# A change to a kernel

A Trainium2 kernel in raw Bass. Each change is traced through the code before it is run; then its result is given, and at the end why.

## The inputs

From the reference program:

~~~python
kernel_name = 'mk_adaln_d2_jaxref_r8_d7b011'
~~~

The reference program's inputs, by name, type and shape:

~~~text
L0_attn_x: float32 [4, 512, 256]
L0_attn_qkv_w: float32 [256, 6144]
L0_attn_qkv_b: float32 [6144]
L0_attn_out_w: float32 [2048, 256]
L0_attn_out_b: float32 [256]
L0_ffn_amp_w: float32 [256, 256]
L0_ffn_amp_b: float32 [256]
L0_ffn_ph_w: float32 [256, 256]
L0_ffn_ph_b: float32 [256]
L0_ffn_ent_w: float32 [2, 256, 1024]
L0_ffn_ent_b: float32 [2, 1024]
L0_ffn_ent_pw: float32 [2, 1024, 256]
L0_ffn_ent_pb: float32 [2, 256]
L0_ffn_path_w: float32 [2, 2, 256, 256]
L0_ffn_path_b: float32 [2, 2, 256]
L0_ffn_phase: float32 [2, 2, 256]
L0_ffn_ln3_g: float32 [2, 256]
L0_ffn_ln3_b: float32 [2, 256]
L0_ffn_ln4_g: float32 [2, 256]
L0_ffn_ln4_b: float32 [2, 256]
L0_c: float32 [4, 256]
L0_wmod: float32 [256, 1536]
L1_attn_w_qkv: float32 [768, 256]
L1_attn_b_qkv: float32 [768]
L1_attn_w_out: float32 [256, 256]
L1_attn_b_out: float32 [256]
L1_ffn_lut: float32 [16]
L1_ffn_gate_idx: int32 [688, 256]
L1_ffn_up_idx: int32 [688, 256]
L1_ffn_down_idx: int32 [256, 688]
L1_c: float32 [4, 256]
L1_wmod: float32 [256, 1536]
~~~

## The kernel

This version passes the check below. Parts that the changes do not touch are left out, as marked.

~~~python
import concourse.bass as bass
from concourse import mybir
F32 = mybir.dt.float32
F16 = mybir.dt.float16
I32 = mybir.dt.int32
ALU = mybir.AluOpType
ACT = mybir.ActivationFunctionType
AX = mybir.AxisListType
ds = bass.ds
P = 128
B, S, D = 4, 512, 256
KT = D // P
TB = S // P
NT = B * TB
H = 16
HD = 128
QKW, VW = 2 * H * HD, H * HD
LE, PWN, EW = 2, 2, 1024
EC = EW // P
# ... lines 20 to 23 left out
IDXW = 2 * KT * INTER + IC * D
EPS = 1e-5
WS = 16.0
PS = 16.0
MASKED = 1e30
VALUE_UNITS = B * H
# ... lines 30 to 36 left out
C_ENTB = C_B1 + 3 * KT
NCOL = C_ENTB + LE * EC
R_OUTB, R_ENTPB, R_PATHB, R_PHASE, R_LN4G, R_LN4B, R_BOUT = 0, 1, 3, 7, 11, 12, 13
# ... lines 40 to 46 left out
class Kit:
# ... lines 48 to 50 left out
    def sem(self, name):
        self.n += 1
        return self.nc.alloc_semaphore(name)
# ... lines 54 to 56 left out
        return self.nc.alloc_sbuf_tensor_at(name, shape, dt, offset=offset)
def wait_apart(e, sem, value, passed):
    e.wait_ge(sem, value)
    if not isinstance(value, int):
        e.sem_inc(passed, 1)
def split3(pe, out, pairs, **kw):
# ... lines 63 to 65 left out
    for i, (a, b) in enumerate(terms):
        ins = pe.matmul(out, a, b, start=(i == 0), stop=(i == len(terms) - 1), **kw)
    return ins
def build(nc, A, upto=9):
# ... lines 70 to 74 left out
    def place(name, shape, dt, at=None):
# ... lines 76 to 82 left out
        assert at + n <= nc.sbuf_usable_end, (name, at + n)
# ... lines 84 to 91 left out
    x = new("x", [P, NT, D], F32)
    hT_hi = new("hT_hi", [P, KT, B * S], F16)
    hT_lo = new("hT_lo", [P, KT, B * S], F16)
    cols = new("cols", [P, NCOL], F32)
# ... lines 96 to 98 left out
    mhalf = new("mhalf", [P, NT], F32)
    stats = new("stats", [P, NT, 6], F32)
    mean = new("mean", [P, NT], F32)
    half_var = new("half_var", [P, 4, NT], F32)
    vareps = new("vareps", [P, NT], F32)
    rstd = new("rstd", [P, NT], F32)
# ... lines 105 to 109 left out
    BIG = region(128 * 1024)
    DEC = region(2 * IDXW * 2)
    WORK = region(21 * 1024)
    end = cur[0]
    assert end <= nc.sbuf_usable_end, end - nc.sbuf_usable_end
    def layout(start):
        p = [start]
        def f(name, shape, dt):
            t, _, p[0] = place(name, shape, dt, p[0])
            return t
        f.pos = p
        return f
# ... lines 122 to 129 stand in the diff
    v_lo = big0("v_lo", [P, TB, VW], F16)
    STAGE = big0.pos[0]
    stg = layout(STAGE)
    NSTAGE = 4
    stage = [stg(f"stage{i}", [P, KT * CHUNK], F32) for i in range(NSTAGE)]
    decoded = layout(DEC)
    wdec_hi = decoded("wdec_hi", [P, IDXW], F16)
    wdec_lo = decoded("wdec_lo", [P, IDXW], F16)
    idx32 = layout(DEC)("idx32", [P, IDXW], I32)
    wk0 = layout(WORK)
# ... lines 140 to 154 left out
    assert wk0.pos[0] <= end, wk0.pos[0] - end
    before = layout(DEC)
    xq0 = [before(f"xq0_{i}", [P, TB, D], F32) for i in range(2)]
    wkm = layout(WORK)
# ... lines 159 to 166 left out
    assert wkm.pos[0] <= end, wkm.pos[0] - end
    bank = [nc.alloc_psum_tensor(f"bank{i}", [P, 512], F32) for i in range(8)]
    gate_rows = nc.dram_tensor("gate_rows", [2 * 2 * B * KT, P], F32, kind="Internal").ap()
    SA, CA, GA, SB, CB, GB = (KT * i for i in range(6))
    s_passed = k.sem("waits_passed")
    def load_gate(sp, layer, which, sem):
        r0 = (layer * 2 + which) * B * KT
        src = gate_rows[r0:r0 + B * KT, :].rearrange("r d -> (r d)")
        return sp.dma_start(gate[:], bass.AP(tensor=src.tensor, offset=src.offset, ap=[[0, P], [1, B * D]])
                            ).then_inc(sem, 16)
    class LayerNorm:
        def __init__(self, tag, xq, tq, banks, layer, scale, shift):
            self.xq, self.tq, self.banks = xq, tq, banks
            self.layer, self.scale, self.shift = layer, scale, shift
            self.stats, self.vareps, self.rstd, self.xn, self.turned, self.tmp, self.hi, self.lo = (
                k.sem(f"{tag}_{n}") for n in ("stats", "vareps", "rstd", "xn", "turned", "modulated", "hi", "lo"))
        def free_slots(self, v):
            v.sem_inc(self.turned, 2 * KT)
            v.sem_inc(self.tmp, KT)
# ... lines 186 to 189 left out
        def normalise(self, v, b0):
            for sl in range(2):
                b = 2 * b0 + sl
                for t in range(TB):
                    v.bn_stats(stats[:, b * TB + t, :], x[:, b * TB + t, :]).then_inc(self.stats, 1)
                v.wait_ge(self.stats, (TB + 5) * b + TB)
                combine_stats(v, self.stats, b, (TB + 5) * b + TB, EPS).then_inc(self.vareps, 1)
            for sl in range(2):
                b = 2 * b0 + sl
                v.wait_ge(self.rstd, b + 1)
                v.wait_ge(self.turned, KT * b + KT)
                for t in range(TB):
                    v.tensor_scalar(self.xq[sl][:, t, :], x[:, b * TB + t, :], mean[:, ds(b * TB + t, 1)],
                                    rstd[:, ds(b * TB + t, 1)], ALU.subtract, ALU.mult).then_inc(self.xn, 1)
        def modulate(self, v, b0):
            for sl in range(2):
                b = 2 * b0 + sl
                for c in range(KT):
                    v.wait_ge(self.turned, 2 * KT + KT * b + c + 1)
                    v.wait_ge(self.lo, KT * b + c + 1)
                    v.tensor_scalar(self.tq[sl][:, c, :], self.banks[c][:, :],
                                    modT[:, self.layer, self.scale + c, ds(b, 1)],
                                    modT[:, self.layer, self.shift + c, ds(b, 1)], ALU.mult, ALU.add
                                    ).then_inc(self.tmp, 1)
# ... lines 214 to 229 left out
        def scalar(self, act, b0):
            for sl in range(2):
                b = 2 * b0 + sl
                for c in range(KT):
                    act.wait_ge(self.tmp, KT + KT * b + c + 1)
                    act.activation(hT_hi[:, c, ds(b * S, S)], self.tq[sl][:, c, :], ACT.Copy).then_inc(self.hi, 1)
        def tensor(self, pe, b0):
            for sl in range(2):
                b = 2 * b0 + sl
                for c in range(KT):
                    pe.wait_ge(self.tmp, KT * b + c + 1)
                    for t in range(TB):
                        if c == 0:
                            pe.wait_ge(self.xn, b * TB + t + 1)
                        ins = pe.transpose(self.banks[c][:, t * P:(t + 1) * P],
                                           self.xq[sl][:, t, c * P:(c + 1) * P], ident[:, :])
                    ins.then_inc(self.turned, 1)
        def wait_parts(self, pe, b):
            pe.wait_ge(self.lo, 2 * KT + KT * b + KT)
    def combine_stats(v, sem, b, done, eps, negative=None):
# ... lines 250 to 253 left out
        v.tensor_tensor(dif, even_mean, odd_mean, ALU.subtract).then_inc(sem, 1)
        v.tensor_tensor(tot, even_mean, odd_mean, ALU.add).then_inc(sem, 1)
        v.scalar_tensor_tensor(m2, even_m2, D * eps, odd_m2, ALU.add, ALU.add).then_inc(sem, 1)
        v.wait_ge(sem, done + 2)
        out, half = (mean, 0.5) if negative is None else (negative, -0.5)
        v.tensor_scalar(out[:, tiles], tot, half, None, ALU.mult).then_inc(sem, 1)
        v.scalar_tensor_tensor(dd, dif, 0.25, dif, ALU.mult, ALU.mult).then_inc(sem, 1)
        v.wait_ge(sem, done + 5)
        return v.scalar_tensor_tensor(vareps[:, tiles], m2, 1.0 / D, dd, ALU.mult, ALU.add)
    s_x, s_cols, s_c, s_wmod = (k.sem(n) for n in ("x_in", "cols_in", "c_in", "wmod_in"))
    s_slp = k.sem("slopes_in")
    s_stage = [k.sem(f"stage_in{i}") for i in range(NSTAGE)]
    s_whi, s_wlo = k.sem("w_hi"), k.sem("w_lo")
    s_idx, s_lut, s_mread = k.sem("idx_in"), k.sem("lut_in"), k.sem("mod_group_read")
    s_const, s_sig, s_sil, s_modp, s_mod, s_gcol, s_gturn, s_grow, s_gout = (
        k.sem(n) for n in ("consts", "sigmoid", "silu", "mod_psum", "mod_done", "gate_cols", "gate_turned",
                           "gate_row", "gate_out"))
    s_vmm, s_vhi, s_vlo = (k.sem(n) for n in ("v_mm", "v_hi_done", "v_lo_done"))
# ... lines 272 to 284 left out
    with nc.Block() as block:
        @block.sync
        def _(sp):
            sp.dma_start(cT[:], A["cT"]).then_inc(s_c, 16)
            sp.dma_start(x[:], A["x"]).then_inc(s_x, 16)
            sp.dma_start(wmod[:], A["wmod"][:, 0]).then_inc(s_wmod, 16)
            for i, (src, c, hi, lo, sign) in enumerate(chunks):
# ... lines 292 to 295 left out
                if i == NSTAGE + 1:
                    sp.wait_ge(s_modp, 2)
                    sp.dma_start(wmod[:], A["wmod"][:, 1]).then_inc(s_wmod, 16)
# ... lines 299 to 323 left out
        def chunk_parts(e, i):
            src, c, hi, lo, sign = chunks[i]
            if e is nc.scalar:
                e.wait_ge(s_stage[i % NSTAGE], 16 * (i // NSTAGE + 1))
                e.activation(chunk_view(hi, c), stage_view(i, hi), ACT.Copy, scale=sign * WS).then_inc(s_whi, 1)
# ... lines 329 to 337 left out
        def _(act):
            act.preload_act_table(ACT.Exp)
            act.wait_ge(s_c, 16)
            act.activation(sig[:], cT[:], ACT.Exp, scale=-1.0).then_inc(s_sig, 1)
# ... lines 342 to 354 left out
        def _(pe):
            def modulation(i):
# ... lines 357 to 360 left out
                for j in tiles:
                    for c in range(KT):
                        ins = pe.matmul(bank[4 + i % 2][:, j * B:(j + 1) * B], wmod[:, c, j * P:(j + 1) * P],
                                        sil[:, (layer * KT + c) * B:(layer * KT + c + 1) * B],
                                        start=(c == 0), stop=(c == KT - 1))
                ins.then_inc(s_modp, 1)
# ... lines 367 to 372 left out
            for u, (g, tt) in enumerate(first_values):
# ... lines 374 to 381 left out
                if u >= 4:
                    pe.wait_ge(s_vlo, u - 3)
# ... lines 384 to 389 left out
        def _(v):
            v.wait_ge(s_sig, 1)
            v.tensor_scalar(sig[:], sig[:], 1.0, None, ALU.add).then_inc(s_sig, 1)
# ... lines 393 to 396 left out
            def modulation(i, done):
# ... lines 398 to 403 left out
                for j in (CA, CB):
                    if j in tiles:
                        v.wait_ge(s_mod, done)
                        v.tensor_scalar(modT[:, layer, j:j + KT, :], modT[:, layer, j:j + KT, :], 1.0, None,
                                        ALU.add).then_inc(s_mod, 1)
# ... lines 409 to 423 left out
            def gates(done):
# ... lines 425 to 433 left out
                v.scalar_tensor_tensor(gcol[:], gsgn[:], -1.0, gcol[:], ALU.add, ALU.mult).then_inc(s_mod, 1)
# ... lines 435 to 437 left out
                v.scalar_tensor_tensor(gcol[:], gsgn[:], -1.0, gcol[:], ALU.add, ALU.mult).then_inc(s_gcol, 1)
                return done + 3
            for i in range(VCH, len(chunks)):
# ... lines 441 to 444 left out
                for u in (2 * (i - VCH), 2 * (i - VCH) + 1):
                    g, tt = first_values[u]
                    v.wait_ge(s_vhi, u + 1)
                    v.tensor_tensor(v_lo[:, tt, g * 512:(g + 1) * 512], vring[u % 4][:, :],
                                    v_hi[:, tt, g * 512:(g + 1) * 512], ALU.subtract).then_inc(s_vlo, 1)
# ... lines 450 to 455 left out
    if upto == 0:
        s_dbg = k.sem("dbg")
        with nc.Block() as block:
            @block.sync
            def _(sp):
                sp.dma_start(A["dbg16"].rearrange("p (a n) -> p a n", a=4)[:, 0:2, :], hT_hi[:]).then_inc(s_dbg, 16)
                sp.dma_start(A["dbg16"].rearrange("p (a n) -> p a n", a=4)[:, 2:4, :], hT_lo[:]).then_inc(s_dbg, 16)
                sp.dma_start(A["out"], x[:]).then_inc(s_dbg, 16)
                sp.dma_start(A["dbg"], gate[:]).then_inc(s_dbg, 16)
# ... lines 465 to 469 left out
    st1 = layout(STAGE)
    bcol = st1("bcol", [P, 3 * H], F32)
    idx16 = st1("idx16", [P, IDXW], F16)
    onehot = st1("onehot", [P, 2, DCHUNK], F16)
# ... lines 474 to 479 stand in the diff
        k.sem(n) for n in ("q_mm", "q_hi_done", "q_lo_done", "k_mm",
                           "k_hi_done", "k_lo_done"))
    (s_alibi, s_scored, s_masked, s_exp, s_inv, s_norm, s_turned, s_pthi, s_ptlo) = (
        k.sem(n) for n in ("alibi_ready", "scored", "masked", "exp_done", "sum_inverse", "normalised",
                           "prob_turned", "pt_hi_done", "pt_lo_done"))
    s_cmm, s_chi, s_clo, s_omm, s_oread, s_xadd = (
        k.sem(n) for n in ("ctx_mm", "ctx_hi_done", "ctx_lo_done", "out_mm", "out_read", "x_added"))
# ... lines 487 to 505 left out
    def run_steps(e, step):
# ... lines 507 to 514 left out
        with e.Fori(0, B - 1) as b:
            with e.Fori(1, 4) as g:
# ... lines 517 to 520 left out
        with e.Fori(1, 3) as g:
# ... lines 522 to 531 left out
    with nc.Block() as block:
        @block.sync
        def _(sp):
# ... lines 535 to 540 stand in the diff
                   allow_small_or_imprecise_dtypes=True).then_inc(s_dist, 1)
            g.wait_ge(s_dist, 1)
            g.affine_select(out=dist[:], in_=dist[:], pattern=[[-1, S]], compare_op=ALU.is_ge, fill=MASKED,
                            base=S - P, channel_multiplier=1).then_inc(s_dist, 1)
            g.tensor_scalar(slopes[:], slopes[:], WS * WS, 1.0, ALU.mult, ALU.mult).then_inc(s_dist, 1)
# ... lines 546 to 553 left out
            def step(n, s, nxt_b, nxt_h, prev_h, boundary, b, last=False, **_):
# ... lines 555 to 562 left out
                if boundary:
                    xb = x[:, ds(TB * (b - 1), TB), :]
                    for t in range(TB):
# ... lines 566 to 568 left out
                        g.tensor_tensor(xt, xt, gob[:, b - 1, :], ALU.add).then_inc(s_xadd, 1)
                    g.wait_ge(s_oread, 2 * b)
                    wait_apart(g, s_xadd, 5 * (b - 1) + TB, s_passed)
                    g.tensor_tensor(xb, xb, osum[:], ALU.add).then_inc(s_xadd, 1)
            run_steps(g, step)
        @block.scalar
        def _(act):
            act.preload_act_table(ACT.Exp)
            act.wait_ge(s_bcol, 3)
            def value_parts(tt, g, u):
                act.wait_ge(s_vmm, u + 1)
                return lambda bk: act.activation(v_hi[:, tt, ds(g * 512, 512)], bk[:, :], ACT.Copy
# ... lines 581 to 591 left out
            act.activation(idx16[:], idx32[:], ACT.Copy).then_inc(s_idx, 1)
# ... lines 593 to 617 left out
        def _(v):
            v.tensor_scalar(bcol[:, 0:H], cols[:, C_QKVB:C_QKVB + H], -WS, None, ALU.mult).then_inc(s_bcol, 1)
# ... lines 620 to 624 left out
            def value_lo(tt, g, u, bk):
                v.wait_ge(s_vhi, u + 1)
                v.tensor_tensor(v_lo[:, tt, ds(g * 512, 512)], bk[:, :], v_hi[:, tt, ds(g * 512, 512)],
                                ALU.subtract).then_inc(s_vlo, 1)
# ... lines 629 to 639 left out
            v.tensor_scalar(lutb[:, 0, :], lutb[:, 0, :], WS, None, ALU.mult).then_inc(s_lut, 1)
# ... lines 641 to 659 left out
            def decode_add(n, m, part, r):
                if not (isinstance(m, int) and m == FIRST):
                    w = weights(part, r)
                    v.wait_ge(s_dec, 4 * n - 8 + 2)
                    v.tensor_tensor(w, w, onehot[:, part, :], ALU.add).then_inc(s_dec, 1)
            def step(n, s, nxt_b, nxt_h, prev_h, values, tt, boundary, b, m, last=False, **_):
# ... lines 666 to 676 left out
                if prev_h is not None:
                    v.wait_ge(s_chi, n)
                    v.scalar_tensor_tensor(ctx_lo[:], pr[0][:, :], bcol[:, ds(2 * H + prev_h, 1)], ctx_hi[:],
                                           ALU.add, ALU.subtract).then_inc(s_clo, 1)
# ... lines 681 to 708 left out
        def _(pe):
# ... lines 710 to 720 left out
            def step(n, s, nxt_b, nxt_h, prev_h, values, tt, boundary, out_first, b, no_values, last=False, **_):
# ... lines 722 to 725 left out
                def turn(u):
                    o = 0
                    for j in PT_UNITS[u]:
                        for t in range(j, TB):
                            ins = pe.transpose(turned_bank[u][:, o:o + P],
                                               prob[:, SOFF[t] + j * P:SOFF[t] + (j + 1) * P], ident[:, :])
                            o += P
                    ins.then_inc(s_turned, 1)
# ... lines 734 to 742 left out
                if prev_h is not None:
# ... lines 744 to 746 left out
                    for j in range(TB):
                        o, w = JOFF[j], (TB - j) * P
                        for vp, pp in ((v_hi, pt_hi), (v_hi, pt_lo), (v_lo, pt_hi)):
                            terms.append((j, vp[:, j, ds(col, HD)], pp[:, o:o + w]))
                    for i, (j, a, p_) in enumerate(terms):
                        ins = pe.matmul(pr[0][:, j * P:512], a, p_, start=(i == 0), stop=(i == len(terms) - 1))
                    ins.then_inc(s_cmm, 1)
# ... lines 754 to 761 left out
                if not last:
# ... lines 763 to 767 left out
                    if values is not None:
                        pe.wait_ge(s_vlo, n + 13)
                    turn(2)
                if prev_h is not None:
                    if out_first and not isinstance(n, int):
                        pe.wait_ge(s_oread, 2 * b)
                    for t in range(TB):
                        for i, (ch, wh) in enumerate(((ctx_hi, wo_hi), (ctx_hi, wo_lo), (ctx_lo, wo_hi))):
                            ins = pe.matmul(oa[t // 2][:, (t % 2) * D:(t % 2 + 1) * D], ch[:, t * P:(t + 1) * P],
                                            wh[:, prev_h, :], start=(out_first and t % 2 == 0 and i == 0),
                                            stop=False, skip_group_check=True)
                    ins.then_inc(s_omm, 1)
            run_steps(pe, step)
    def dump_x():
        s_dbg = k.sem("dbg")
        with nc.Block() as block:
            @block.sync
            def _(sp):
                sp.dma_start(A["out"], x[:]).then_inc(s_dbg, 16)
                sp.wait_ge(s_dbg, 16)
# ... lines 788 to 803 stand in the diff
    brow_hi = b2("brow_hi", [1, 4, D], F16)
    brow_lo = b2("brow_lo", [1, 4, D], F16)
    gg = b2("gg", [P, B, D], F32)
    NSL = 3
# ... lines 808 to 822 stand in the diff
    (s_wrap, s_sin, s_gg, s_xb, s_h, s_hhi, s_hlo, s_mm, s_st, s_ve, s_rs, s_xn, s_tn, s_fin, s_xb2) = (
        k.sem(n) for n in ("wrapped", "sine", "gate_ln4", "x_bias", "h_new", "h_hi", "h_lo", "stage_mm",
                           "stage_stats", "stage_vareps", "stage_rstd", "stage_xn", "stage_turned",
                           "stage_gated", "x_stage_added"))
    SQRT2 = 2.0 ** 0.5
    TWO_PI = 6.283185
# ... lines 829 to 835 stand in the diff
        first()
        with e.Fori(0, LAST // NSL) as i:
            for s in range(NSL):
                body(NSL * i + s, s)
        last()
# ... lines 841 to 863 stand in the diff
            for b in range(B):
                gb_ = gate[:, b * D:(b + 1) * D]
                g.tensor_tensor(gb_, gb_, b4, ALU.mult).then_inc(s_gg, 1)
            g.wait_ge(s_gg, 2 * B)
            g.wait_ge(ln1.xn, NT)
            with g.Fori(0, B) as b:
                for t in range(TB):
                    xt = x[:, b * TB + t, :]
                    g.tensor_tensor(xt, xt, gate[:, ds(b * D, D)], ALU.add).then_inc(s_xb, 1)
            with g.Fori(0, B) as b:
# ... lines 874 to 877 left out
            def inverse(kk):
# ... lines 879 to 882 left out
                g.tensor_tensor(nmr[:, tiles], nmean[:, tiles], rstd[:, tiles], ALU.mult).then_inc(s_rs, 1)
# ... lines 884 to 893 left out
            def add_x(b):
                xb = x[:, b * TB:(b + 1) * TB, :]
                g.wait_ge(s_fin, b + 1)
                g.tensor_tensor(xb, xb, xnq[(LAST + b) % NSL][:], ALU.add).then_inc(s_xb2, 1)
            def last():
                g.wait_ge(s_xb, NT)
                inverse(NU - 2)
                inverse(NU - 1)
                for b in range(B):
                    add_x(b)
            units(g, first, body, last)
# ... lines 905 to 915 stand in the diff
                    for f in range(KT):
                        act.wait_ge(s_z, 4 * b + 2 * w + f + 1)
                        bc = (C_AMPB, C_PHB)[w] + f
                        act.activation((sigm, tanh)[w][:, f, ds(b * S, S)], bank[2 * w + f][:, :],
                                       (ACT.Sigmoid, ACT.Tanh)[w], bias=cols[:, bc:bc + 1], scale=1.0 / WS
                                       ).then_inc(s_act2, 1)
            def weight_hi(i):
                act.wait_ge(s_wp, i + 1)
                act.activation(wst_hi[:, ORDER[i], :, :], wst[:], ACT.Copy, scale=WS).then_inc(s_whi2, 1)
            z_act(0)
# ... lines 926 to 933 stand in the diff
                act.activation(tanh[:, :, ds(b * S, S)], tanh[:, :, ds(b * S, S)], ACT.Sin, scale=PI_
                               ).then_inc(s_sin, 1)
            def sine_hi(b):
                act.wait_ge(s_h, KT * b + KT)
                for c in range(KT):
                    act.activation(hT_hi[:, c, ds(b * S, S)], sigm[:, c, ds(b * S, S)], ACT.Copy
                                   ).then_inc(s_hhi, 1)
            sine(0)
            with act.Fori(1, B) as b:
# ... lines 943 to 949 stand in the diff
                act.wait_ge(s_tn, KT * kk + KT)
                for t in range(TB):
                    col = ds((kk % B) * TB + t, 1)
                    act.activation(xnq[s][:, t, :], bank[2 * s + t // 2][:, (t % 2) * D:(t % 2 + 1) * D],
                                   ACT.Identity, bias=nmr[:, col], scale=rstd[:, col]).then_inc(s_xn, 1)
            def first():
                normalise(0, 0)
                normalise(1, 1)
            def body(j, s):
                b = j % B
                for c in range(KT):
                    act.wait_ge(s_h, KT * (B + j) + c + 1)
                    act.activation(hT_hi[:, c, ds(b * S, S)], hq[s][:, c, :], ACT.Copy).then_inc(s_hhi, 1)
                normalise(j + 2, (s + 2) % NSL)
            def last():
                normalise(NU - 2, (NU - 2) % NSL)
# ... lines 966 to 968 left out
                for t in range(TB):
                    col = (B - 1) * TB + t
                    act.activation(xnq[s][:, t, :], bank[2 * s + t // 2][:, (t % 2) * D:(t % 2 + 1) * D],
                                   ACT.Identity, bias=nmr[:, col:col + 1], scale=rstd[:, col:col + 1]
# ... lines 973 to 975 left out
        def _(pe):
            def z(b):
                ln1.wait_parts(pe, b)
                for w in range(2):
                    for f in range(KT):
                        pe.wait_ge(s_act2, 4 * b + 2 * w + f + 1)
                        split3(pe, bank[2 * w + f][:, :],
# ... lines 983 to 1007 stand in the diff
                for t in range(TB):
                    if t % 2 == 0:
                        pe.wait_ge(s_xn, TB * kk + t + 2)
# ... lines 1011 to 1018 left out
                    for br in (brow_hi, brow_lo):
                        terms.append((ones16[:, :], br[:, ds(st, 1), :].rearrange("p a d -> p (a d)")))
                    for i, (a, w) in enumerate(terms):
# ... lines 1022 to 1028 stand in the diff
            def body(j, s):
                product(j + 2, (s + 2) % NSL)
                pe.wait_ge(s_xn, NSL * TB + TB * j + TB)
                for c in range(KT):
                    pe.wait_ge(s_h, KT * (B + j - 1) + c + 1)
                    for t in range(TB):
                        ins = pe.transpose(bank[6 + c][:, t * P:(t + 1) * P], xnq[s][:, t, c * P:(c + 1) * P],
                                           ident[:, :])
                    ins.then_inc(s_tn, 1)
# ... lines 1038 to 1040 left out
            units(pe, first, body, last)
        @block.vector
        def _(v):
            ln1.free_slots(v)
# ... lines 1045 to 1051 stand in the diff
            v.tensor_scalar(turnm[:], ph, ROUND, None, ALU.add).then_inc(s_ph, 1)
            v.wait_ge(s_ph, 1)
# ... lines 1054 to 1060 stand in the diff
                                   amph_hi[:].rearrange("p a k d -> p (a k d)"),
                                   ALU.mult, ALU.subtract).then_inc(s_alo, 1)
# ... lines 1063 to 1069 stand in the diff
                    m = turnm[:, l * PWN + p_, :]
                    pw = path[:, l, p_, :, :]
                    for c in range(KT):
                        v.scalar_tensor_tensor(pw[:, c, :], m, SQRT2, pw[:, c, :], ALU.mult, ALU.mult
                                               ).then_inc(s_mod2, 1)
                    pb = brows[0:1, LE + l * PWN + p_, :]
                    v.scalar_tensor_tensor(pb, turnm[0:1, l * PWN + p_, :], SQRT2, pb, ALU.mult, ALU.mult
                                           ).then_inc(s_mod2, 1)
                    n += 3
            v.wait_ge(s_mod2, n)
            def stage_weight(i, n):
                st = ORDER[i]
                l = st // 2
                if st % 2:
                    v.tensor_tensor(wst[:], path[:, l, 0, :, :], path[:, l, 1, :, :], ALU.add).then_inc(s_mod2, 1)
                    v.tensor_tensor(wrow[:], brows[0:1, LE + 2 * l, :], brows[0:1, LE + 2 * l + 1, :], ALU.add
                                    ).then_inc(s_brow, 1)
                    n += 1
# ... lines 1088 to 1096 stand in the diff
                v.wait_ge(s_mod2, n)
                for c in range(KT):
                    diag = wst[:, c, c * P:(c + 1) * P]
                    v.tensor_tensor(diag, diag, ident[:], ALU.add).then_inc((s_mod2, s_wp)[c], 1)
                v.wait_ge(s_brow, 3 * i + 2)
                v.scalar_tensor_tensor(brow_lo[:, st, :], wrow[:], WS, brow_hi[:, st, :], ALU.mult, ALU.subtract
                                       ).then_inc(s_brow, 1)
                v.wait_ge(s_whi2, i + 1)
                v.scalar_tensor_tensor(wst_lo[:, st, :, :].rearrange("p k d -> p (k d)"),
                                       wst[:].rearrange("p k d -> p (k d)"), WS,
                                       wst_hi[:, st, :, :].rearrange("p k d -> p (k d)"), ALU.mult, ALU.subtract
                                       ).then_inc(s_wlo2, 1)
                v.wait_ge(s_brow, 3 * i + 3)
# ... lines 1110 to 1117 stand in the diff
                v.tensor_scalar(hq[2][:], th, 0.75, -2.0, ALU.is_gt, ALU.mult).then_inc(s_wrap, 1)
                v.wait_ge(s_wrap, 2 * b + 1)
                v.scalar_tensor_tensor(th, hq[2][:], 0.25, th, ALU.add, ALU.add).then_inc(s_wrap, 1)
# ... lines 1121 to 1126 left out
            wrap(0)
            with v.Fori(1, B) as b:
                v.wait_ge(s_wrap, 2 * b)
# ... lines 1130 to 1137 stand in the diff
                    v.wait_ge(s_mm, TB * kk + 2 * (t // 2) + 2)
                    v.bn_stats(stats[:, ds(b * TB + t, 1), :].rearrange("p a n -> p (a n)"),
                               bank[2 * s + t // 2][:, (t % 2) * D:(t % 2 + 1) * D]).then_inc(s_st, 1)
                v.wait_ge(s_st, (TB + 5) * kk + TB)
                combine_stats(v, s_st, b, (TB + 5) * kk + TB, EPS * WS * WS, nmean
# ... lines 1143 to 1146 left out
            def body(j, s):
                statistics(j + 2, (s + 2) % NSL)
                st = j // B
                for c in range(KT):
                    gc = C_LN + (st % 2) * 2 * LE * KT + (st // 2) * KT + c
                    v.wait_ge(s_tn, NSL * KT + KT * j + c + 1)
                    v.wait_ge(s_hlo, KT * (B + j - NSL) + c + 1)
                    v.tensor_scalar(hq[s][:, c, :], bank[6 + c][:, :], cols[:, ds(gc, 1)],
                                    cols[:, ds(gc + LE * KT, 1)], ALU.mult, ALU.add).then_inc(s_h, 1)
# ... lines 1156 to 1172 left out
    b3 = layout(BIG)
    P3 = b3.pos[0]
# ... lines 1175 to 1179 left out
    v1_hi = b3("v1_hi", [P, NT, D], F16)
    v1_lo = b3("v1_lo", [P, NT, D], F16)
    bcol1 = b3("bcol1", [P, 3 * KT], F32)
    boutb = b3("boutb", [P, D], F32)
    T3 = b3.pos[0]
# ... lines 1185 to 1208 left out
    (s_wq1, s_bout, s_gate3, s_whi3, s_wlo3, s_bc3, s_pmm, s_phi, s_plo) = (
        k.sem(n) for n in ("wq1_in", "bout_in", "gate3_in", "w1_hi", "w1_lo", "bias1_cols",
                           "proj1_mm", "proj1_hi", "proj1_lo"))
    with nc.Block() as block:
        @block.sync
        def _(sp):
            sp.dma_start(wq1[:], A["wqkv1"]).then_inc(s_wq1, 16)
            sp.dma_start(wo1[:], A["wout1"]).then_inc(s_wq1, 16)
            sp.dma_start(boutb[:], bass.AP(tensor=A["rows"].tensor, offset=R_BOUT * D, ap=[[0, P], [1, D]])
                         ).then_inc(s_bout, 16)
# ... lines 1219 to 1228 left out
        def _(act):
            act.preload_act_table(ACT.Exp)
            act.wait_ge(s_wq1, 32)
            act.activation(wq1_hi[:, :, 0:D], wq1[:, :, 0:D], ACT.Copy, scale=-WS).then_inc(s_whi3, 1)
            act.activation(wq1_hi[:, :, D:3 * D], wq1[:, :, D:3 * D], ACT.Copy, scale=WS).then_inc(s_whi3, 1)
            act.activation(wo1_hi[:], wo1[:], ACT.Copy, scale=WS).then_inc(s_whi3, 1)
            ln2.scalar(act, 0)
            act.wait_ge(s_bc3, 3)
            def projections(b):
# ... lines 1238 to 1241 left out
                for i in range(2):
                    act.wait_ge(s_pmm, 6 * b + 4 + i + 1)
                    act.activation(v1_hi[:, ds(b * TB + 2 * i, 2), :], bank[4 + i][:, :].rearrange(
                        "p (t d) -> p t d", t=2), ACT.Copy).then_inc(s_phi, 1)
# ... lines 1246 to 1250 left out
        def _(v):
# ... lines 1252 to 1259 left out
            v.scalar_tensor_tensor(wo1_lo[:], wo1[:], WS, wo1_hi[:], ALU.mult, ALU.subtract).then_inc(s_wlo3, 1)
# ... lines 1261 to 1266 left out
            def projections(b):
                for i in range(2 * KT):
                    v.wait_ge(s_phi, 6 * b + i + 1)
                    v.scalar_tensor_tensor(qk1_lo[:, i, ds(b * S, S)], bank[i][:, :], bcol1[:, i:i + 1],
                                           qk1_hi[:, i, ds(b * S, S)], ALU.add, ALU.subtract).then_inc(s_plo, 1)
# ... lines 1272 to 1281 left out
        def _(pe):
            def projections(b):
# ... lines 1284 to 1289 left out
                for i in range(2):
                    pe.wait_ge(s_plo, 6 * b + 4 + i + 1)
                    for t in (2 * i, 2 * i + 1):
                        tok = b * S + t * P
                        ins = split3(pe, bank[4 + i][:, (t % 2) * D:(t % 2 + 1) * D],
                                     [((hT_hi[:, c, ds(tok, P)], hT_lo[:, c, ds(tok, P)]),
                                       (wq1_hi[:, c, 2 * D:3 * D], wq1_lo[:, c, 2 * D:3 * D])) for c in range(KT)])
                    ins.then_inc(s_pmm, 1)
# ... lines 1298 to 1303 left out
    (s_sc1, s_mn1, s_mb1, s_ex1, s_iv1, s_nm1, s_tn1, s_th1, s_tl1, s_cm1, s_ch1, s_cl1, s_om1, s_or1, s_xa1,
     s_gb1) = (
        k.sem(n) for n in ("scored1", "min1", "min1_scaled", "exp1", "inverse1", "normalised1", "turned1",
# ... lines 1307 to 1309 left out
    TRB = (4, 5, 0, 1)
# ... lines 1311 to 1314 left out
        step(B, first=False, last=True)
    with nc.Block() as block:
# ... lines 1317 to 1337 left out
        def _(act):
            act.preload_act_table(ACT.Exp)
            def step(i, first, last):
                if not last:
                    for t in range(TB):
                        act.wait_ge(s_mb1, TB * i + t + 1)
                        act.activation(prob1[:, t, :], bank[t][:, :], ACT.Exp, bias=sminb[:, t:t + 1],
                                       scale=-SCALE1, accum_out=ssum1[:, t:t + 1]).then_inc(s_ex1, 1)
# ... lines 1346 to 1389 left out
        def _(pe):
            def step(i, first, last):
# ... lines 1392 to 1401 left out
                if not first:
# ... lines 1403 to 1411 left out
                    for q in range(2):
                        for t in (2 * q, 2 * q + 1):
                            ins = split3(pe, bank[2 + q][:, (t % 2) * D:(t % 2 + 1) * D],
# ... lines 1415 to 1417 left out
                if not last:
                    pe.wait_ge(s_nm1, TB * i + TB)
                    for j in range(TB):
                        for t in range(TB):
                            ins = pe.transpose(bank[TRB[j]][:, t * P:(t + 1) * P],
# ... lines 1423 to 1440 left out
        k.sem(n) for n in ("gate4_in", "gate_mm", "up_mm", "silu_done", "product", "m_hi", "m_lo", "down_mm",
                           "down_read", "x_final", "stored"))
# ... lines 1443 to 1448 left out
    with nc.Block() as block:
# ... lines 1450 to 1531 left out
        def _(pe):
# ... lines 1533 to 1542 left out
            def down(b):
                pe.wait_ge(s_mlo, 2 + IC * b + IC)
                for q in range(2):
                    pe.wait_ge(s_dread, 2 * b + q + 1)
                    for t in (2 * q, 2 * q + 1):
# ... lines 1548 to 1553 left out
                        ins = split3(pe, bank[4 + q][:, (t % 2) * D:(t % 2 + 1) * D], pairs)
# ... lines 1555 to 1614 left out
~~~

## The check

Each version is built for the chip and then run in the instruction-level simulator with its race detector on. The run must end, and the outputs must be finite and agree with the reference within bounds. A version can fail by a data race, a semaphore race, a deadlock, NaN or inf, wrong values, a read of memory that it has not written, or a refusal by the build. The simulator fills memory that was never written with NaN and refuses most reads of bytes that still belong to an earlier tile.

## Change 1, to the kernel above

~~~diff
--- before.py
+++ after.py
@@ -122,8 +122,10 @@
     big0 = layout(BIG)
     wqk_hi = big0("wqk_hi", [P, KT, QKW], F16)
     wqk_lo = big0("wqk_lo", [P, KT, QKW], F16)
+    WV = big0.pos[0]
     wv_hi = big0("wv_hi", [P, KT, VW], F16)
     wv_lo = big0("wv_lo", [P, KT, VW], F16)
+    WO = big0.pos[0]
     wo_hi = big0("wo_hi", [P, H, D], F16)
     wo_lo = big0("wo_lo", [P, H, D], F16)
     v_hi = big0("v_hi", [P, TB, VW], F16)
@@ -474,6 +476,15 @@
     outb = st1("outb", [P, D], F32)
     gob = st1("gob", [P, B, D], F32)
     osum = st1("osum", [P, TB, D], F32)
+    early = layout(WV)
+    entwT = [early("entwT0", [P, EC, D], F32)]
+    entpw = [early("entpw0", [P, EC, D], F32)]
+    assert early.pos[0] <= WO
+    tail = layout(st1.pos[0])
+    rows = tail("rows", [P, 6, D], F32)
+    amph = tail("amph", [P, 2, KT, D], F32)
+    assert tail.pos[0] <= DEC
+    s_rows2, s_amph, s_ent = (k.sem(n) for n in ("rows_in", "amph_in", "ent_in"))
     s_dec = k.sem("decoded")
     s_rows, s_bcol, s_dist, s_gob = (k.sem(n) for n in ("outb_in", "bias_cols", "dist", "gate_bias"))
     (s_qmm, s_qhi, s_qlo, s_kmm, s_khi, s_klo) = (
@@ -535,6 +546,14 @@
             sp.dma_start(outb[:], bass.AP(tensor=A["rows"].tensor, offset=R_OUTB * D, ap=[[0, P], [1, D]])
                          ).then_inc(s_rows, 16)
             sp.wait_ge(s_rows, 16)
+            for r0, n in ((R_PHASE, 4), (R_LN4G, 2)):
+                sp.dma_start(rows[:, r0 - R_PHASE:r0 - R_PHASE + n, :].rearrange("p r d -> p (r d)"),
+                             bass.AP(tensor=A["rows"].tensor, offset=r0 * D, ap=[[0, P], [1, n * D]])
+                             ).then_inc(s_rows2, 16)
+            sp.dma_start(amph[:], A["amph"]).then_inc(s_amph, 16)
+            sp.wait_ge(s_vlo, VALUE_UNITS)
+            sp.dma_start(entwT[0][:], A["entwT"][:, 0]).then_inc(s_ent, 16)
+            sp.dma_start(entpw[0][:], A["entpw"][:, 0]).then_inc(s_ent, 16)
         @block.gpsimd
         def _(g):
             g.iota(dist[:], pattern=[[-1, S]], base=S - P, channel_multiplier=1,
@@ -788,16 +807,16 @@
     if upto == 1:
         dump_x()
         return
-    b2 = layout(BIG)
-    amph = b2("amph", [P, 2, KT, D], F32)
+    b2a = layout(BIG)
+    entwT.append(b2a("entwT1", [P, EC, D], F32))
+    entpw.append(b2a("entpw1", [P, EC, D], F32))
+    path = b2a("path", [P, LE, PWN, KT, D], F32)
+    brows = b2a("brows", [1, 6, D], F32)
+    wst = b2a("wst", [P, KT, D], F32)
+    assert b2a.pos[0] <= WV
+    b2 = layout(WO)
     amph_hi = b2("amph_hi", [P, 2, KT, D], F16)
     amph_lo = b2("amph_lo", [P, 2, KT, D], F16)
-    entwT = b2("entwT", [P, LE, EC, D], F32)
-    entpw = b2("entpw", [P, LE, EC, D], F32)
-    path = b2("path", [P, LE, PWN, KT, D], F32)
-    rows = b2("rows", [P, 6, D], F32)
-    brows = b2("brows", [1, 6, D], F32)
-    wst = b2("wst", [P, KT, D], F32)
     wst_hi = b2("wst_hi", [P, 4, KT, D], F16)
     wst_lo = b2("wst_lo", [P, 4, KT, D], F16)
     wrow = b2("wrow", [1, D], F32)
@@ -808,15 +827,15 @@
     xnq = [b2(f"xnq{i}", [P, TB, D], F32) for i in range(NSL)]
     hq = [b2(f"hq{i}", [P, KT, S], F32) for i in range(NSL)]
     tanh = b2("tanh", [P, KT, B * S], F32)
-    turnm = b2("turnm", [P, LE * PWN, D], F32)
-    nmr = b2("nmr", [P, NT], F32)
-    nmean = b2("nmean", [P, NT], F32)
+    assert b2.pos[0] <= st1.pos[0], b2.pos[0] - st1.pos[0]
     wk2 = layout(WORK)
+    nmr = wk2("nmr", [P, NT], F32)
+    nmean = wk2("nmean", [P, NT], F32)
+    turnm = wk2("turnm", [P, LE * PWN, D], F32)
     sigm = wk2("sigm", [P, KT, B * S], F32)
-    assert b2.pos[0] <= DEC and wk2.pos[0] <= end, (b2.pos[0] - DEC, wk2.pos[0] - end)
+    assert wk2.pos[0] <= end, wk2.pos[0] - end
     ln1 = LayerNorm("ln1", xnq[0:2], hq[0:2], bank[6:8], 0, CB, SB)
-    (s_amph, s_rows2, s_path, s_ent, s_gate2) = (k.sem(n) for n in ("amph_in", "rows_in", "path_in", "ent_in",
-                                                                   "gate2_in"))
+    s_path, s_gate2 = (k.sem(n) for n in ("path_in", "gate2_in"))
     (s_ahi, s_alo, s_ph, s_mod2, s_wp, s_whi2, s_wlo2, s_wmm, s_brow, s_wready, s_z, s_act2) = (
         k.sem(n) for n in ("amph_hi_done", "amph_lo_done", "phase_turns", "path_mod", "stage_w", "stage_w_hi",
                            "stage_w_lo", "ent_product", "bias_row", "stage_w_ready", "z_psum", "z_act"))
@@ -829,7 +848,7 @@
     PI_ = 3.1415925
     ROUND = 12582912.0
     g4, b4 = rows[:, 4, :], rows[:, 5, :]
-    ORDER = (1, 3, 0, 2)
+    ORDER = (0, 1, 3, 2)
     NU = 4 * B
     LAST = 3 * B
     def units(e, first, body, last):
@@ -841,23 +860,18 @@
     with nc.Block() as block:
         @block.sync
         def _(sp):
-            sp.dma_start(amph[:], A["amph"]).then_inc(s_amph, 16)
-            for r0, n in ((R_PHASE, 4), (R_LN4G, 2)):
-                sp.dma_start(rows[:, r0 - R_PHASE:r0 - R_PHASE + n, :].rearrange("p r d -> p (r d)"),
-                             bass.AP(tensor=A["rows"].tensor, offset=r0 * D, ap=[[0, P], [1, n * D]])
-                             ).then_inc(s_rows2, 16)
             sp.dma_start(brows[:].rearrange("p r d -> p (r d)"), A["rows"][:, R_ENTPB * D:R_PHASE * D]
-                         ).then_inc(s_rows2, 16)
+                         ).then_inc(s_path, 16)
             sp.dma_start(path[:], A["path"]).then_inc(s_path, 16)
             load_gate(sp, 0, 1, s_gate2)
-            sp.dma_start(entwT[:], A["entwT"]).then_inc(s_ent, 16)
-            sp.dma_start(entpw[:], A["entpw"]).then_inc(s_ent, 16)
+            sp.dma_start(entwT[1][:], A["entwT"][:, 1]).then_inc(s_ent, 16)
+            sp.dma_start(entpw[1][:], A["entpw"][:, 1]).then_inc(s_ent, 16)
         @block.gpsimd
         def _(g):
             ln1.gpsimd(g, 0)
             ln1.gpsimd(g, 1)
             g.wait_ge(s_gate2, 16)
-            g.wait_ge(s_rows2, 48)
+            g.wait_ge(s_rows2, 32)
             for b in range(B):
                 g.tensor_tensor(gg[:, b, :], gate[:, b * D:(b + 1) * D], g4, ALU.mult).then_inc(s_gg, 1)
             g.wait_ge(s_gg, B)
@@ -905,11 +919,11 @@
         @block.scalar
         def _(act):
             act.preload_act_table(ACT.Sin)
+            act.wait_ge(s_amph, 16)
+            act.activation(amph_hi[:], amph[:], ACT.Copy, scale=WS).then_inc(s_ahi, 1)
             act.wait_ge(s_ph, 2)
             act.activation(turnm[:], turnm[:], ACT.Sin, scale=-TWO_PI).then_inc(s_ph, 1)
             act.preload_act_table(ACT.Sigmoid)
-            act.wait_ge(s_amph, 16)
-            act.activation(amph_hi[:], amph[:], ACT.Copy, scale=WS).then_inc(s_ahi, 1)
             ln1.scalar(act, 0)
             def z_act(b):
                 for w in range(2):
@@ -926,8 +940,8 @@
             ln1.scalar(act, 1)
             with act.Fori(1, B) as b:
                 z_act(b)
-            weight_hi(0)
-            weight_hi(1)
+            for i in range(3):
+                weight_hi(i)
             act.preload_act_table(ACT.Sin)
             def sine(b):
                 act.wait_ge(s_wrap, 2 * b + 2)
@@ -943,7 +957,6 @@
                 sine(b)
                 sine_hi(b - 1)
             sine_hi(B - 1)
-            weight_hi(2)
             weight_hi(3)
             def normalise(kk, s):
                 act.wait_ge(s_rs, 2 * kk + 2)
@@ -983,25 +996,26 @@
                                [((amph_hi[:, w, c, f * P:(f + 1) * P], amph_lo[:, w, c, f * P:(f + 1) * P]),
                                  (hT_hi[:, c, ds(b * S, S)], hT_lo[:, c, ds(b * S, S)]))
                                 for c in range(KT)]).then_inc(s_z, 1)
+            def ent_product(l):
+                pe.wait_ge(s_ent, 32 * (l + 1))
+                for dt in range(KT):
+                    for kc in range(EC):
+                        ins = pe.matmul(bank[4][:, dt * D:(dt + 1) * D], entwT[l][:, kc, dt * P:(dt + 1) * P],
+                                        entpw[l][:, kc, :], start=(kc == 0), stop=(kc == EC - 1))
+                for kc in range(EC):
+                    ins = pe.matmul(bank[5][0:1, 0:D], cols[:, C_ENTB + l * EC + kc:C_ENTB + l * EC + kc + 1],
+                                    entpw[l][:, kc, :], start=(kc == 0), stop=(kc == EC - 1))
+                ins.then_inc(s_wmm, 1)
+            ent_product(0)
             ln1.tensor(pe, 0)
             pe.wait_ge(s_alo, 1)
             z(0)
             ln1.tensor(pe, 1)
             with pe.Fori(1, B) as b:
                 z(b)
-            pe.wait_ge(s_ent, 32)
+            pe.wait_ge(s_wready, 1)
+            ent_product(1)
             pe.wait_ge(s_act2, 4 + 4 * B)
-            for l in range(LE):
-                if l == 1:
-                    pe.wait_ge(ln1.tmp, KT + KT * B)
-                for dt in range(KT):
-                    for kc in range(EC):
-                        ins = pe.matmul(bank[5 * l + dt][:, 0:D], entwT[:, l, kc, dt * P:(dt + 1) * P],
-                                        entpw[:, l, kc, :], start=(kc == 0), stop=(kc == EC - 1))
-                for kc in range(EC):
-                    ins = pe.matmul(bank[5 * l + 2][0:1, 0:D], cols[:, C_ENTB + l * EC + kc:C_ENTB + l * EC + kc + 1],
-                                    entpw[:, l, kc, :], start=(kc == 0), stop=(kc == EC - 1))
-                ins.then_inc(s_wmm, 1)
             def product(kk, s):
                 st, b = kk // B, kk % B
                 pe.wait_ge(s_hlo, KT * kk + KT)
@@ -1022,7 +1036,7 @@
                         ins = pe.matmul(out, a, w, start=(i == 0), stop=(i == len(terms) - 1))
                     ins.then_inc(s_mm, 1)
             def first():
-                pe.wait_ge(s_wready, LE + 1)
+                pe.wait_ge(s_wready, 2 * LE - 1)
                 product(0, 0)
                 product(1, 1)
                 pe.wait_ge(s_wready, 2 * LE)
@@ -1045,7 +1059,8 @@
             v.sem_inc(s_act2, 4)
             v.sem_inc(s_xn, NSL * TB)
             v.sem_inc(s_tn, NSL * KT)
-            v.wait_ge(s_rows2, 48)
+            ln1.normalise(v, 0)
+            v.wait_ge(s_rows2, 32)
             ph = rows[:, 0:4, :]
             v.tensor_scalar(ph, ph, 1.0 / 6.283185307179586, 0.125, ALU.mult, ALU.add).then_inc(s_mod2, 1)
             v.wait_ge(s_mod2, 1)
@@ -1054,7 +1069,6 @@
             v.scalar_tensor_tensor(turnm[:].rearrange("p a d -> p (a d)"), turnm[:].rearrange("p a d -> p (a d)"),
                                    -ROUND, ph.rearrange("p a d -> p (a d)"), ALU.add, ALU.subtract
                                    ).then_inc(s_ph, 1)
-            ln1.normalise(v, 0)
             v.wait_ge(s_ahi, 1)
             v.scalar_tensor_tensor(amph_lo[:].rearrange("p a k d -> p (a k d)"),
                                    amph[:].rearrange("p a k d -> p (a k d)"), WS,
@@ -1063,7 +1077,7 @@
             ln1.modulate(v, 0)
             ln1.vector(v, 1)
             v.wait_ge(s_ph, 3)
-            v.wait_ge(s_path, 16)
+            v.wait_ge(s_path, 32)
             n = 1
             for l in range(LE):
                 for p_ in range(PWN):
@@ -1088,9 +1102,9 @@
                 else:
                     v.wait_ge(s_wmm, l + 1)
                     for c in range(KT):
-                        v.tensor_copy(wst[:, c, :], bank[5 * l + c][:, 0:D]).then_inc(s_mod2, 1)
+                        v.tensor_copy(wst[:, c, :], bank[4][:, c * D:(c + 1) * D]).then_inc(s_mod2, 1)
                     n += 2
-                    v.tensor_tensor(wrow[:], bank[5 * l + 2][0:1, 0:D], brows[0:1, l, :], ALU.add
+                    v.tensor_tensor(wrow[:], bank[5][0:1, 0:D], brows[0:1, l, :], ALU.add
                                     ).then_inc(s_brow, 1)
                 v.wait_ge(s_brow, 3 * i + 1)
                 v.tensor_scalar(brow_hi[:, st, :], wrow[:], WS, None, ALU.mult).then_inc(s_brow, 1)
@@ -1110,8 +1124,8 @@
                 v.wait_ge(s_wlo2, i + 1)
                 v.sem_inc(s_wready, 1)
                 return n + 1
-            n = stage_weight(0, n)
-            n = stage_weight(1, n)
+            for i in range(3):
+                n = stage_weight(i, n)
             def wrap(b):
                 th = tanh[:, :, ds(b * S, S)]
                 v.wait_ge(s_act2, 4 + 4 * b + 4)
@@ -1130,8 +1144,7 @@
                 wrap(b)
                 sine_times(b - 1)
             sine_times(B - 1)
-            n = stage_weight(2, n)
-            n = stage_weight(3, n)
+            stage_weight(3, n)
             def statistics(kk, s):
                 b = kk % B
                 for t in range(TB):
~~~

### Trace

1. The hunks in order.
   - Layout marks: `WV` and `WO` are taken inside BIG.
   - Attention setup: `entwT0`/`entpw0` go over wv. `rows`/`amph` go after st1. `s_rows2`, `s_amph` and `s_ent` are created earlier.
   - Attention SP: five DMAs are added, two of them behind `s_vlo`.
   - Phase 2 layout: b2a lies in [BIG, WV) and b2 starts at WO. `nmr`, `nmean` and `turnm` move to WORK.
   - `ORDER` becomes (0,1,3,2).
   - Phase 2 SP: `brows` now counts on `s_path`, and only layer 1 of ent is loaded, on `s_ent`.
   - GpSimd waits `s_rows2` 32.
   - ScalarE: `amph_hi` comes first, and three `weight_hi` calls precede the sine.
   - PE: `ent_product(l)` uses banks 4 and 5, with product 0 at the start and product 1 after `s_wready` 1.
   - VectorE: `normalise` moves to the front, `s_path` is waited at 32, weights are read from banks 4 and 5, and three stages run early.

2. Space, in bytes from BIG.
   - wqk is 2 x 16384, so WV = 32768. wv is 2 x 8192, so WO = 49152. `early` is 8192 + 8192 and ends at exactly 49152, so its assert holds.
   - b2a is 8192 + 8192 + 8192 (path) + 6144 (brows) + 2048 (wst). It does not come to 32768 by inspection of wst: `[P, KT, D]` F32 is 2 x 256 x 4 = 2048, and the sum is exactly 32768 = WV.
   - WORK holds 64 + 64 + 4096 + 16384 = 20608 of 21504.
   - b2 against `st1.pos[0]`, and tail against DEC, depend on INTER and DCHUNK, whose lines are left out. Those totals cannot be formed.

3. Could the early ent DMAs overwrite wv while a value matmul still reads it? `sp.wait_ge(s_vlo, VALUE_UNITS)` asks for 64. A batch has 4 token blocks x 4 groups = 16 units, so four batches make 64. Each `s_vlo` increment follows `v.wait_ge(s_vhi, u + 1)`, which follows ScalarE's `act.wait_ge(s_vmm, u + 1)`. Thus 64 means that every value matmul has finished. The count is reachable, and the write is ordered.

4. Does a live phase 2 tile cover an early one? b2a stops at WV and b2 starts at WO, so the ent 0 tiles are untouched. `assert b2.pos[0] <= st1.pos[0]` keeps b2 below `rows` and `amph`. The tail bytes lie in the old stage area, whose readers are in the previous block.

5. Counts of the moved loads.
   - `s_rows2` receives two DMAs, 32 in all, and both waits ask for 32.
   - `s_path` receives brows and path, 32, and VectorE waits 32 before touching either.
   - `s_amph` receives 16. Each of these waits asks for the semaphore's whole total, so no partial count can satisfy it.

6. `s_ent` is different. Attention SP issues `entwT[0]` and `entpw[0]`, each `.then_inc(s_ent, 16)`. Phase 2 SP issues `entwT[1]` and `entpw[1]` on the same semaphore, for a total of 64. PE begins with `ent_product(0)`: `pe.wait_ge(s_ent, 32 * (l + 1))`, which is 32.

7. Does anything hold the layer 1 DMAs until the layer 0 ones have landed? After the layer 0 issue SP has no printed `s_ent` wait and goes to the end of the block. In phase 2 it issues brows, path, gate and the two layer 1 loads with no wait between. The only waits on `s_ent` are PE's own. So all four DMAs may be outstanding when PE waits for 32.

8. Can issue order or the block boundary close that? The Trainium skill's DMA page says completion is not FIFO per issuing engine, that a DMA's count builds up from separate engines, and that two in-flight DMAs sharing a semaphore can satisfy the earlier one's wait before its data lands. A block boundary orders the engines' instructions. No printed line makes it wait for an outstanding DMA, and the Trainium skill does not say that it would. For example, 16 from `entwT[0]` plus 16 from `entpw[0]` and `entwT[1]` together reach 32 with `entpw[0]` still unfinished. The suspicion stands: increments from different DMAs can meet the wait. In time layer 0 will usually land long before, since value units end before the last heads.

9. PSUM. z uses banks 0 to 3, ln1 uses 6 and 7, ent uses 4 and 5. In bank 4 the dt=0 group of 8 matmuls ends before dt=1 starts with `start`, so the cleared bits cost nothing. `ent_product(1)` follows `pe.wait_ge(s_wready, 1)`. Stage 0 raises that only after waiting on `s_mod2` (copies of bank 4) and `s_brow` (bank 5). Product 2 reuses banks 4 and 5 after `s_wready` 4, when stage 3 has read them.

10. Removed wait `pe.wait_ge(ln1.tmp, KT + KT * B)`: it protected bank 6 or 7 from ent 1, which no longer goes there. For later transposes, `z` calls `ln1.wait_parts`. Its `lo` count follows ScalarE's `hi`, which follows `tmp`, so the bank reads precede.

11. Weight order.
    - i=0 is st 0 (`s_wmm` 1), i=1 is st 1, i=2 is st 3, i=3 is st 2 (`s_wmm` 2).
    - `first()` waits 3, enough for stage 0's weights, and then 4.
    - wst reuse is held by `s_whi2` and `s_wlo2` of each i. n grows by 3 for an even stage and 2 for an odd one, as its increments do.

12. Deadlock? PE leaves the z loop before waiting on `s_wready` 1. ScalarE leaves the z_act loop before `weight_hi(0)`. VectorE needs `s_wmm` 2 only at i=3, after the sine, by which time PE has passed `ent_product(1)`. The moved `normalise` asks `turned` for KT and 2*KT, which `free_slots` supplies. ScalarE's `amph_hi` needs only the DMA. No cycle appears.

13. Weighing. Values, banks and counts trace correctly. The one open place is the intermediate wait at 32 on a semaphore that four unordered DMAs raise. It is met at the first PE instructions of phase 2, so a semaphore race is the forecast. The remaining doubt is whether the block boundary, or the detector's treatment of one queue, orders the two pairs.

Verdict before the run: it fails with a semaphore race (chance of passing: 32 in 100).

### Result

The version failed with a semaphore race.

~~~text
SemaphoreRace: SP (I-5567) increments semaphore 137:ent_in from 32 to 48 and is not ordered after PE (I-6275)'s wait for it >= 32, which can be met by SP (I-693) (incremented it to 16), SP (I-694) (incremented it to 32) and also by SP (I-694) (incremented it to 32) and this update: on hardware the wait may pass after either.
~~~

## Trying a fix

Step 8 found this fault. PE (I-6275) is `ent_product(0)` waiting for 32; SP (I-693) and (I-694) are the layer 0 loads, SP (I-5567) the `entwT[1]` load. The layer 1 increments must be ordered after both layer 0 increments, and an SP wait does that without another semaphore.

~~~diff
--- before.py
+++ after.py
@@ -865,4 +865,5 @@
             sp.dma_start(path[:], A["path"]).then_inc(s_path, 16)
             load_gate(sp, 0, 1, s_gate2)
+            sp.wait_ge(s_ent, 32)
             sp.dma_start(entwT[1][:], A["entwT"][:, 1]).then_inc(s_ent, 16)
             sp.dma_start(entpw[1][:], A["entpw"][:, 1]).then_inc(s_ent, 16)
~~~

Before SP passes 32, only the two layer 0 loads can raise `s_ent`, so 32 means both landed. Both layer 1 increments then follow the ones PE counted, and 64 is the full total. SP waits only for loads already issued, so no cycle arises, and no space or count changes. The remaining risk is a second fault hidden behind this one, in the moved tiles or in left-out lines; the printed waits give no sign of one. Chance of passing: 86 in 100.

The patched version passed the check.

The run confirms that the added `sp.wait_ge(s_ent, 32)` ends the semaphore race, and that the race hid no second fault that the check finds; the patched version was not run on a chip. The patch cures the fault and keeps the split loads. It gives up any overlap between the two layers' `s_ent` loads. "The layer 1 increments must be ordered after both layer 0 increments" is too narrow: order after PE's wait would also do.

## Why change 1 failed

For a wait for at least a count, a later increment is safe when it is ordered after the wait, or after the increments that the wait counted; this follows from how the check treats such waits. Before the change both ent loads were issued in one block, two DMAs on `s_ent`, and PE's `pe.wait_ge(s_ent, 32)` asked for the whole total.

On a chip the hazard is real by the DMA page of the Trainium skill: DMAs in flight that share a semaphore can fill each other's count, so 32 may be reached with part of `entpw[0]` not landed. That overlap is improbable here, because attention work lies between the loads; not run.

The trace in hindsight. Steps 6 to 8 decided it.

One step is false in its words. Step 2 says b2a "does not come to 32768 by inspection of wst", then sums to exactly that: 8192 + 8192 + 8192 + 6144 + 2048 = 32768 = `WV`. In the same step, `early` ending at 49152 and WORK holding 20608 of 21504 hold, as do the 64 value units of step 3.

The result settles the doubt of step 13: the block boundary did not order the pairs for the detector. The totals against `st1.pos[0]` and `DEC` rested on left-out lines; the failing version reached the simulator, so those asserts held. The patched version's pass bears out the banks, weight order and absence of a cycle in steps 9 to 12, as far as the check sees them.

To carry over. When a change splits loads counted on one semaphore so that a consumer waits for only the first part, check that the later DMAs are issued after that wait has passed or after the first part's increments have all arrived, or that each part has its own semaphore.
